# A change to a kernel

A Trainium2 kernel in raw Bass. Each change is traced through the code before it is run; then its result is given, and at the end why.

## The inputs

From the reference program:

~~~python
kernel_name = 'mk_gnn_preln_d2_gnn_r64_96c50f'
~~~

The reference program's inputs, by name, type and shape:

~~~text
x: float32 [50000, 128]
src: int32 [12500]
dst: int32 [12500]
edge_attr_128: float32 [12500, 128]
edge_weight1: float32 [12500, 1]
L0_gnn_W_in: float32 [128, 128]
L0_gnn_b_in: float32 [128]
L0_gnn_Wq: float32 [2, 128, 128]
L0_gnn_bq: float32 [2, 128]
L0_gnn_Wk: float32 [2, 128, 128]
L0_gnn_bk: float32 [2, 128]
L0_gnn_Wv: float32 [2, 128, 128]
L0_gnn_bv: float32 [2, 128]
L0_gnn_We: float32 [2, 1, 128]
L0_gnn_Wskip: float32 [2, 128, 128]
L0_gnn_bskip: float32 [2, 128]
L0_gnn_Wbeta: float32 [2, 384, 1]
L0_gnn_bn_gamma: float32 [2, 128]
L0_gnn_bn_beta: float32 [2, 128]
L1_gnn_u: float32 [64, 128]
L1_gnn_W1a: float32 [256, 256]
L1_gnn_b1a: float32 [256]
L1_gnn_W1b: float32 [256, 128]
L1_gnn_b1b: float32 [128]
L1_gnn_W2a: float32 [384, 256]
L1_gnn_b2a: float32 [256]
L1_gnn_W2b: float32 [256, 128]
L1_gnn_b2b: float32 [128]
~~~

## The kernel

This version passes the check below. Parts that the changes do not touch are left out, as marked.

~~~python
from collections import namedtuple
from contextlib import ExitStack, contextmanager
import concourse.bass as bass
from concourse import mybir
ALU = mybir.AluOpType
ACT = mybir.ActivationFunctionType
F32 = mybir.dt.float32
I32 = mybir.dt.int32
NODES, EDGES, D, HEADS, LAYERS = 50000, 12500, 128, 4, 2
HD = D // HEADS
TILE, TILES = 125, 4
CH = TILE * TILES
NCHUNK, ECHUNK = NODES // CH, EDGES // CH
# ... lines 14 to 21 left out
def made(k):
    return k + AHEAD + 1
def pipeline(eng, n, unroll, stages, peel=0):
    head = max(lag for lag, _ in stages) + peel
    turns = (n - head) // unroll
    def peeled(t):
        for lag, stage in stages:
            if 0 <= t - lag < n:
                stage(t - lag, (t - lag) % unroll, (t - lag) // unroll)
    for t in range(head):
        peeled(t)
    with eng.Fori(0, turns) as i:
        for s in range(unroll):
            for lag, stage in stages:
                d = head + s - lag
                stage(unroll * i + d, d % unroll, i + d // unroll)
    for t in range(head + unroll * turns, n + head - peel):
        peeled(t)
@contextmanager
def phase(nc, name, also=()):
# ... lines 42 to 50 left out
    with ExitStack() as ctx:
        yield Group(
            sb=lambda n, s, d=F32: ctx.enter_context(nc.sbuf_tensor(f"{name}_{n}", s, d)),
            ps=lambda n, s=(128, 512): ctx.enter_context(nc.psum_tensor(f"{name}_{n}", list(s), F32)),
            stage=lambda n: sem(n, AHEAD),
            count=lambda n: sem(n),
            loaded=lambda n, u: [sem(f"{n}{s}") for s in range(u)],
            stored=lambda n, u: [sem(f"{n}{s}", 16) for s in range(u)],
# ... lines 59 to 62 left out
def hold(sp, seen, sem, value):
    sp.wait_ge(sem, value)
    sp.sem_inc(seen, 1)
def rows_of(table, row0):
    return table[bass.ds(row0, CH), :].rearrange("(p j) f -> p (j f)", j=TILES)
def cols_of(table, col0, n=CH):
    return table[:, bass.ds(col0, n)]
# ... lines 70 to 78 left out
def flat(buf, q):
    return buf[:, q].rearrange("p j f -> p (j f)")
def tile_cols(t, j, ordered):
    return t[:, j:CH:TILES] if ordered else t[:, j * TILE:(j + 1) * TILE]
def by_tile(ps):
    return ps[:, 0:CH].rearrange("f (j p) -> f j p", j=TILES)
def in_order(t, ordered):
    return t.rearrange("f (p j) -> f j p", j=TILES) if ordered else t.rearrange("f (j p) -> f j p", j=TILES)
def prepare(nc, a, w, scratch, early):
    with phase(nc, "prep") as ph, nc.Block() as block:
        loaded, ones_made, pool_made = ph.count("loaded"), ph.count("ones_made"), ph.count("pool_made")
# ... lines 90 to 106 left out
        def _(sp):
            def load(dst, src):
# ... lines 109 to 130 left out
        def _(act):
            def load(dst, src):
# ... lines 133 to 202 left out
        def _(pe):
            pe.wait_ge(loaded, all_loaded)
            pe.wait_ge(ones_made, 8)
            for l in range(LAYERS):
                last = pe.transpose(ps[:, l * D:(l + 1) * D], w.Wskip[:, l], w.ident[:])
# ... lines 208 to 212 left out
            for h in range(2):
                last = pe.matmul(psg[:, 300 + h:301 + h], w2u[:, h * 128:(h + 1) * 128], ucol[:], start=True, stop=True)
            last.then_inc(pe_made, 1)
def norm_stats(dve, x, st, stats_made):
    for j in range(x.shape[1]):
        last = dve.bn_stats(st[:, j], x[:, j])
    last.then_inc(stats_made, 1)
def norm_aggr(dve, st, mv, stats_seen, aggr_made):
    dve.sem_inc(stats_seen, 1)
    for j in range(st.shape[1]):
        last = dve.bn_aggr(mv[:, j], st[:, j])
# ... lines 224 to 226 left out
def norm_relu(act, xn, x, rstd, nb, sem):
    for j in range(x.shape[1]):
        last = act.activation(xn[:, j], x[:, j], ACT.Relu, bias=nb[:, j:j + 1], scale=rstd[:, j:j + 1])
    last.then_inc(sem, 1)
def to_T(pe, ps, rows, ident, sem):
    for j in range(TILES):
        last = pe.transpose(ps[:, j * TILE:(j + 1) * TILE], rows[:, j], ident[0:TILE, 0:TILE])
    last.then_inc(sem, 1)
def to_rows(pe, ps, t, ident, ordered, sem):
    for j in range(TILES):
        last = pe.transpose(ps[0:TILE, j * D:(j + 1) * D], tile_cols(t, j, ordered), ident[:])
    last.then_inc(sem, 1)
def first_layer_in(nc, a, w, scratch, early):
    U, X, DST, SRC, BY_ACT = 6, 18, 4, 5, (0, 2)
    chunks = NCHUNK + 2 * ECHUNK
    rounds = chunks // U
    with phase(nc, "first", (early.written, early.flagged)) as ph:
        index = ph.sb("index", [TILE, 2, 2, TILES], I32)
        x = ph.sb("x", [TILE, X, TILES, D])
        xn = ph.sb("xn", [TILE, 2, TILES, D])
        st = ph.sb("st", [TILE, 2, TILES, 6])
        mv = ph.sb("mv", [TILE, 2, U * TILES, 2])
        rstd, nb = (ph.sb(n, [TILE, 2, U * TILES]) for n in ("rstd", "nb"))
        ve, half_bits, guess_bits = ph.sb("ve", [TILE, U * TILES]), ph.sb("half_bits", [TILE, U * TILES], I32), ph.sb("guess_bits", [TILE, U * TILES], I32)
        root, part = ph.sb("root", [TILE, 2, U * TILES]), ph.sb("part", [TILE, 2, U * TILES])
        h0, sig = ph.sb("h0", [128, 2, CH]), ph.sb("sig", [128, 2, CH])
        h1, y = ph.sb("h1", [128, U, CH]), ph.sb("y", [128, U, CH])
        cont, ywn = ph.sb("cont", [128, 2, CH]), ph.sb("ywn", [128, CH])
        psT, psW, psX, psZ = ([ph.ps(f"{n}{s}") for s in range(2)] for n in ("psT", "psW", "psX", "psZ"))
        x_loaded = ph.loaded("x_loaded", X)
# ... lines 257 to 277 left out
        with nc.Block() as block:
            @block.sync
            def _(sp):
                ph.start(sp)
                def load(k):
# ... lines 283 to 285 left out
                def load_index(k):
# ... lines 287 to 324 left out
            def _(pool):
                def fetch(k):
# ... lines 327 to 329 left out
                    end, half = (q - 2) // 2, q % 2
# ... lines 331 to 341 left out
            def _(dve):
# ... lines 343 to 348 left out
                def stats(k):
# ... lines 350 to 352 left out
                def aggr(k):
# ... lines 354 to 363 left out
                def newton(i):
                    def step(k):
                        if k % U != U - 1:
                            return
                        s = k // U % 2
                        guess = root[:, i - 1] if i else guess_bits[:].bitcast(F32)
                        after(dve.tensor_tensor(part[:, 0], ve[:], guess, ALU.mult))
                        after(dve.scalar_tensor_tensor(out=part[:, 1], in0=part[:, 0], scalar=-0.5, in1=guess, op0=ALU.mult, op1=ALU.mult))
                        if i == 2:
                            dve.wait_ge(m.xn, made(k - 2 * U))
                        after(dve.scalar_tensor_tensor(out=rstd[:, s] if i == 2 else root[:, i], in0=part[:, 1], scalar=1.5, in1=guess,
                                                       op0=ALU.add, op1=ALU.mult))
                        if i == 2:
                            dve.scalar_tensor_tensor(out=nb[:, s], in0=mv[:, s, :, 0], scalar=-1.0, in1=rstd[:, s],
                                                     op0=ALU.mult, op1=ALU.mult).then_inc(m.nb, 1)
# ... lines 379 to 397 left out
                def ystats(k):
# ... lines 399 to 414 left out
            def _(pe):
                def turn(k):
# ... lines 417 to 433 left out
            def _(act):
                def make_xn(k):
# ... lines 436 to 498 left out
def dense_second(nc, a, w, scratch):
    U = 8
    with phase(nc, "second") as ph:
# ... lines 502 to 506 left out
        sig = ph.sb("sig", [128, 2, CH])
# ... lines 508 to 523 left out
        def edges(stage, unit=4):
            def step(k, q, r):
                if q % unit == 0:
                    stage(2 * r + q // unit, q // unit, r)
            return step
        with nc.Block() as block:
            @block.sync
            def _(sp):
                ph.start(sp)
                sp.dma_start(src[:], a["src"].rearrange("(p t) -> p t", t=NCHUNK)).then_inc(src_loaded, 16)
                def load(t, q, r):
# ... lines 535 to 606 left out
            def _(dve):
# ... lines 608 to 624 left out
                def ystats(k, q, r):
                    dve.wait_ge(m.y, made(k))
                    dve.bn_stats(w.ystats[:, bass.ds(k * 6, 6)], y[:, q]).then_inc(m.ystats, 1)
                def spread(c, s, r):
# ... lines 629 to 656 left out
            def _(pe):
                def turn(k, q, r):
# ... lines 659 to 674 left out
def dense_last(nc, a, w, scratch, out):
    U = 8
    with phase(nc, "last") as ph:
# ... lines 678 to 683 left out
        xn = ph.sb("xn", [TILE, 2, TILES, D])
# ... lines 685 to 687 left out
        rstd = ph.sb("rstd", [TILE, 4, TILES])
        nb = ph.sb("nb", [TILE, 4, TILES])
        g = ph.sb("g", [128, 2, CH])
        hid = ph.sb("hid", [128, 4, 2, CH])
        o = ph.sb("o", [TILE, U, TILES, D])
        psR = [ph.ps(f"psR{s}") for s in range(2)]
        psT, psE = ph.ps("psT"), ph.ps("psE")
        psH = [ph.ps(f"psH{h}") for h in range(2)]
        psO = [ph.ps(f"psO{s}") for s in range(2)]
        y_loaded, x_loaded = ph.loaded("y_loaded", 4), ph.loaded("x_loaded", 4)
# ... lines 698 to 706 left out
        def edges(stage, unit=4):
            def step(k, q, r):
                if q % unit == 0:
                    stage(2 * r + q // unit, q // unit, r)
            return step
        with nc.Block() as block:
            @block.sync
            def _(sp):
                ph.start(sp)
                def load(t, q, r):
                    hold(sp, ph.seen, m.bn, made(2 * t + 1 - U))
                    sp.dma_start(pair_cols(yin, q), cols_of(scratch.yT, t * 2 * CH, 2 * CH)).then_inc(y_loaded[q], 16)
# ... lines 719 to 731 left out
                def load_edges(c, s, r):
                    hold(sp, ph.seen, e.rows, made(c - 2))
                    sp.dma_start(eyn[:, s], cols_of(scratch.ydT, e_col(c))).then_inc(e_loaded[s], 16)
                    sp.dma_start(ehd[:, s], cols_of(scratch.hdT, e_col(c))).then_inc(e_loaded[s], 16)
                    sp.dma_start(flat(exd, s), rows_of(scratch.xd, e_col(c))).then_inc(e_loaded[s], 16)
# ... lines 737 to 740 left out
                for s in range(2):
                    sp.wait_ge(e_stored[s], 16 + 32 * len(range(s, ECHUNK, 2)))
# ... lines 743 to 746 left out
            def _(act):
                def bn(k, q, r):
                    act.wait_ge(y_loaded[q // 2], 16 * r + 16)
                    act.wait_ge(m.turned, made(k - 2))
                    act.activation(act1[:, q % 2], yin[:, q], ACT.Relu, bias=w.bn[:, 1:2], scale=w.bn[:, 0:1]).then_inc(m.bn, 1)
                def make_xn(k, q, r):
                    act.wait_ge(m.nb, made(k))
                    act.wait_ge(m.xT, made(k - 2))
                    norm_relu(act, xn[:, q % 2], x1[:, q], rstd[:, q % 4], nb[:, q % 4], m.xn)
                def make_g(k, q, r):
                    act.wait_ge(m.xT, made(k))
                    act.wait_ge(m.hidden, made(k - 2))
                    act.activation(g[:, q % 2], psT[:, 0:CH], ACT.Identity).then_inc(m.g, 1)
                def make_hid0(k, q, r):
                    act.wait_ge(m.hidden, made(k))
                    act.wait_ge(m.o_ps, made(k - 4))
                    act.activation(hid[:, q % 4, 0], psH[0][:, 0:CH], ACT.Relu, bias=w.b2u[:, 0:1]).then_inc(m.hid0, 1)
                def edges_bn(c, s, r):
                    act.wait_ge(e_loaded[s], 48 * r + 48)
                    act.wait_ge(e.h3, made(c - 2))
                    act.activation(eact[:, s], eyn[:, s], ACT.Relu, bias=w.bn[:, 1:2], scale=w.bn_neg[:]).then_inc(e.bn, 1)
                pipeline(act, NCHUNK, U, [(9, make_hid0), (7, make_g), (5, make_xn), (0, bn), (3, edges(edges_bn))])
            @block.gpsimd
            def _(pool):
                def add_h2(k, q, r):
                    pool.wait_ge(x_loaded[q // 2], 64 * r + 64)
                    pool.wait_ge(m.x1, made(k - 4))
                    pool.tensor_tensor(xh[:, q % 4], xin[:, q], hin[:, q], ALU.add).then_inc(m.xh, 1)
                def make_rstd(k, q, r):
                    pool.wait_ge(m.aggr, made(k))
                    pool.wait_ge(m.xn, made(k - 4))
                    pool.tensor_tensor(ve[:, q % 4], mv[:, q % 4, :, 1], w.eps[0:TILE, 0:TILES], ALU.add).then_inc(m.eps, 1)
                    pool.wait_ge(m.eps, made(k))
                    pool.tensor_tensor(rstd[:, q % 4], ve[:, q % 4], w.power[0:TILE, 0:TILES], ALU.pow).then_inc(m.rstd, 1)
                def add_bias(k, q, r):
# ... lines 782 to 786 left out
            def _(dve):
                def make_x1(k, q, r):
# ... lines 789 to 793 left out
                    dve.tensor_tensor(flat(x1, q), psR[q % 2][0:TILE], flat(xh, q % 4), ALU.add).then_inc(m.x1, 1)
                def stats(k, q, r):
                    dve.wait_ge(m.x1, made(k))
                    dve.wait_ge(m.aggr, made(k - 4))
                    norm_stats(dve, x1[:, q], st[:, q % 4], m.stats)
                def aggr(k, q, r):
                    dve.wait_ge(m.stats, made(k))
                    dve.wait_ge(m.xn, made(k - 4))
                    norm_aggr(dve, st[:, q % 4], mv[:, q % 4], m.seen, m.aggr)
                def bias(k, q, r):
                    dve.wait_ge(m.rstd, made(k))
                    dve.wait_ge(m.xn, made(k - 4))
                    norm_bias(dve, nb[:, q % 4], mv[:, q % 4], rstd[:, q % 4], m.nb)
                def make_hid1(k, q, r):
                    dve.wait_ge(m.hidden, made(k))
                    dve.wait_ge(m.o_ps, made(k - 4))
                    dve.tensor_scalar(hid[:, q % 4, 1], psH[1][:, 0:CH], w.b2u[:, 1:2], 0.0, ALU.add, ALU.max).then_inc(m.hid1, 1)
                def make_o(k, q, r):
# ... lines 812 to 815 left out
                    dve.tensor_tensor(flat(o, q), psO[q % 2][0:TILE], flat(x1b, q), ALU.add).then_inc(m.o, 1)
# ... lines 817 to 820 left out
                def edges_rows(c, s, r):
                    dve.wait_ge(e.turned, made(c))
                    dve.wait_ge(e_stored[s], 32 * r + 16)
                    dve.tensor_tensor(flat(erows, s), psE[0:TILE], flat(exd, s), ALU.add).then_inc(e.rows, 1)
                pipeline(dve, NCHUNK, U, [(4, edges(edges_h3)), (6, edges(edges_rows)), (9, make_hid1), (4, bias), (2, make_x1), (11, make_o), (2, stats), (2, aggr)])
            @block.tensor
            def _(pe):
                def turn(k, q, r):
                    pe.wait_ge(m.bn, made(k))
                    pe.wait_ge(m.x1, made(k - 2))
                    to_rows(pe, psR[q % 2], act1[:, q % 2], w.ident, False, m.turned)
                def turn_back(k, q, r):
                    pe.wait_ge(m.xn, made(k))
                    pe.wait_ge(m.g, made(k - 1))
                    to_T(pe, psT, xn[:, q % 2], w.ident, m.xT)
                def hidden(k, q, r):
                    pe.wait_ge(m.g, made(k))
                    pe.wait_ge(m.hid0, made(k - 1))
                    pe.wait_ge(m.hid1, made(k - 1))
                    for h in range(2):
                        last = pe.matmul(psH[h][:, 0:CH], w.W2a[:, 0, h * 128:(h + 1) * 128], g[:, q % 2], start=True, stop=True)
                    last.then_inc(m.hidden, 1)
                def output(k, q, r):
                    pe.wait_ge(m.hid0, made(k))
                    pe.wait_ge(m.hid1, made(k))
                    pe.wait_ge(m.o, made(k - 2))
                    for j in range(TILES):
                        for h in range(2):
                            last = pe.matmul(psO[q % 2][0:TILE, j * D:(j + 1) * D], tile_cols(hid[:, q % 4, h], j, False), w.W2b[:, h],
                                             start=(h == 0), stop=(h == 1))
                    last.then_inc(m.o_ps, 1)
                def turn_edges(c, s, r):
                    pe.wait_ge(e.h3, made(c))
                    pe.wait_ge(e.rows, made(c - 1))
                    to_rows(pe, psE, eh3[:, s], w.ident, True, e.turned)
                pipeline(pe, NCHUNK, U, [(5, edges(turn_edges)), (1, turn), (8, hidden), (6, turn_back), (10, output)])
def by_edge(t):
    return t.rearrange("f (p j) -> f j p", j=TILES)
# ... lines 859 to 870 left out
def steps(n, stages):
    for t in range(min(0, min(lag for lag, _ in stages)), n + max(lag for lag, _ in stages)):
        for lag, stage in stages:
            if 0 <= t - lag < n:
                stage(t - lag)
def weight_row(a, k):
    return a["edge_weight1"][k * CH:(k + 1) * CH, :].rearrange("e o -> o e")
def compact_flags(scratch):
    t = scratch.ct[0:1, 0:CH + 1]
    return bass.AP(t.tensor, t.offset, [[CH, ECHUNK], [1, CH + 1]])
# ... lines 881 to 884 left out
def attention(nc, a, w, scratch, l):
    U, C = 4, ECHUNK
    with phase(nc, f"att{l}") as ph:
        hd, hs = ph.sb("hd", [128, C, CH]), ph.sb("hs", [128, C, CH])
        ew = ph.sb("ew", [1, U, CH])
        qs, prod = ph.sb("qs", [128, 2, CH]), ph.sb("prod", [128, 2, CH])
        sel = ph.sb("sel", [128, C, 128])
# ... lines 892 to 895 left out
        fwd, bwd, run, ex, wt = (ph.sb(n, [128, CH]) for n in ("fwd", "bwd", "run", "ex", "wt"))
# ... lines 897 to 899 left out
        vs, pv = qs, prod
        ewb = run_cont[:, :, 0:CH]
        o, sig, dx = (ph.sb(n, [128, 2, CH]) for n in ("o", "sig", "dx"))
        yn = ph.sb("yn", [128, U, CH])
        kj = dx
        bank = [ph.ps(f"bank{i}") for i in range(8)]
        psQ, psK, psS, psT = bank[0:2], bank[2:4], bank[4], bank[5]
        psV, psB = bank[0:2], bank[2:4]
        psX, psZ = [bank[4], bank[6]], [bank[5], bank[7]]
        in_loaded, ew_loaded, ewb_loaded, cont_loaded = (ph.loaded(n, U) for n in ("in_loaded", "ew_loaded", "ewb_loaded", "cont_loaded"))
        win_loaded, made_first = ph.count("win_loaded"), ph.count("made_first")
        idx = ph.sb("idx", [TILE, C, TILES], I32)
        idx_loaded, moved = ph.loaded("idx_loaded", U), ph.loaded("moved", U)
        if l == 0:
# ... lines 914 to 921 stand in the diff
        loads = 32 if l == 0 else 16
        LAST = C - 1
        with nc.Block() as block:
            @block.sync
            def _(sp):
                ph.start(sp)
                sp.wait_ge(made_first, 1)
                for h in range(HEADS):
                    sp.dma_start(cont[32 * h:32 * h + C], compact_flags(scratch)).then_inc(win_loaded, 16)
                def load_index(k):
                    q = k % U
                    if k >= U:
                        hold(sp, ph.seen, idx_loaded[q], 16 * (k // U))
                    sp.dma_start(idx[:, k], index_slot(scratch.src_row if l else scratch.end_index, k * CH)).then_inc(idx_loaded[q], 16)
                def load(k):
                    q = k % U
                    if k >= U:
                        hold(sp, ph.seen, in_loaded[q], loads * (k // U))
# ... lines 940 to 945 stand in the diff
                    sp.dma_start(ewb[:, q], weight_row(a, k).to_broadcast([128, CH])).then_inc(ewb_loaded[q], 16)
                def load_weight(k):
                    q = k % U
                    hold(sp, ph.seen, m.v, made(k - U))
                    sp.dma_start(ew[:, q], weight_row(a, k)).then_inc(ew_loaded[q], 16)
                def load_cont(k):
                    q = k % U
                    hold(sp, ph.seen, m.yn, made(k - U))
                    if k < U:
                        hold(sp, ph.seen, m.kj, made(LAST))
                    sp.dma_start(run_cont[:, q], cont_window(scratch, k * CH)).then_inc(cont_loaded[q], 16)
                def store(k):
# ... lines 958 to 964 stand in the diff
                steps(C, [(0, load_weight), (0, load_cont), (4, store)])
# ... lines 966 to 971 stand in the diff
                    pe.wait_ge(moved[k % U], 16 * TILES * (k // U + 1))
                    pe.wait_ge(m.hs, made(k - 1))
                    to_T(pe, psT, rows[:, k % U], w.ident, m.xT)
                def query_key(k):
                    s = k % 2
                    pe.wait_ge(in_loaded[k % U], loads * (k // U + 1))
                    if l == 1:
                        pe.wait_ge(m.hs, made(k))
                    pe.wait_ge(m.qs, made(k - 2))
# ... lines 981 to 986 stand in the diff
                def value(k):
                    if k < 2:
                        pe.wait_ge(m.kj, made(LAST))
                        pe.wait_ge(m.qs, made(LAST))
                    pe.wait_ge(ew_loaded[k % U], 16 * (k // U + 1))
                    pe.wait_ge(m.vs, made(k - 2))
                    pe.matmul(psV[k % 2][:, 0:CH], w.Wv[:, l], hs[:, k], start=True, stop=False)
                    pe.matmul(psV[k % 2][:, 0:CH], w.We[:, l], ew[:, k % U], start=False, stop=True).then_inc(m.v, 1)
                def spread(k):
                    pe.wait_ge(m.weight, made(0))
                    pe.wait_ge(m.pv, made(k - 2))
                    pe.matmul(psB[k % 2][:, 0:CH], sel[:, k], wt[:], start=True, stop=True).then_inc(m.spread, 1)
                def skip(k):
                    pe.wait_ge(m.dx, made(k - 2))
                    pe.wait_ge(m.sig, made(k - 2))
                    pe.matmul(psX[k % 2][:, 0:CH], w.Wskip[:, l], hd[:, k], start=True, stop=True)
                    pe.matmul(psZ[k % 2][:, 0:CH], w.gate_h[:, l], hd[:, k], start=True, stop=False).then_inc(m.xz, 1)
# ... lines 1004 to 1010 stand in the diff
                pool.memset(cont[:], 0.0).then_inc(made_first, 1)
                if l == 0:
                    pool.iota(er[:], [[CH, C], [1, TILES], [0, MAPW]], base=NODES, channel_multiplier=TILES).then_inc(made_first, 1)
                    pool.wait_ge(made_first, 2)
                def fetch(k):
                    q = k % U
                    pool.wait_ge(idx_loaded[q], 16 * (k // U) + 16)
                    pool.wait_ge(m.xT, made(k - U))
                    gather(pool, ph.seen, rows[:, q], scratch.h2, idx[:, k], moved[q])
                def scatter(k):
                    q = k % U
                    pool.wait_ge(idx_loaded[q], 16 * (k // U) + 16)
                    scatter_ends(pool, ph.seen, scratch.node_map, er[:, k], idx[:, k], moved[q])
                steps(C, [(0, fetch if l else scatter)])
            @block.scalar
            def _(act):
                def source(k):
                    act.wait_ge(m.xT, made(k))
                    act.activation(by_edge(hs[:, k]), by_tile(psT), ACT.Identity).then_inc(m.hs, 1)
                def query(k):
# ... lines 1031 to 1036 stand in the diff
                    act.activation(vs[:, k % 2], psV[k % 2][:, 0:CH], ACT.Identity, bias=w.bv[:, l:l + 1]).then_inc(m.vs, 1)
                def gate(k):
# ... lines 1039 to 1045 stand in the diff
            @block.vector
            def _(dve):
                n = 0
                def after(ins):
                    nonlocal n
                    n += 1
                    ins.then_inc(compact, 1)
                    dve.wait_ge(compact, n)
                def product(k):
                    s = k % 2
                    dve.wait_ge(ewb_loaded[k % U], 16 * (k // U + 1))
                    dve.wait_ge(m.qk, made(k))
                    dve.scalar_tensor_tensor(out=kj[:, s], in0=ewb[:, k % U], scalar=w.We_col[:, l:l + 1], in1=psK[s][:, 0:CH],
                                             op0=ALU.mult, op1=ALU.add).then_inc(m.kj, 1)
                    dve.wait_ge(m.kj, made(k))
                    dve.wait_ge(m.qs, made(k))
                    dve.wait_ge(m.score, made(k - 2))
                    dve.scalar_tensor_tensor(out=prod[:, s], in0=kj[:, s], scalar=w.bk[:, l:l + 1], in1=qs[:, s],
                                             op0=ALU.add, op1=ALU.mult).then_inc(m.prod, 1)
# ... lines 1065 to 1089 left out
                for z, none in ((zmax, -BIG), (zsum, 0.0)):
                    dve.memset(z[:, 0, 31:32], none)
                    last = dve.memset(z[:, 1, 0:1], none)
                after(last)
                after(dve.tensor_tensor(ind[:], w.ident[:, 0:32], w.ident[:, 32:64], ALU.add))
                after(dve.tensor_tensor(ind[:], ind[:], w.ident[:, 64:96], ALU.add))
                after(dve.tensor_tensor(ind[:], ind[:], w.ident[:, 96:128], ALU.add))
                after(dve.tensor_tensor(sel[:], w.blocks[:].rearrange("p (o m) -> p o m", o=1).to_broadcast([128, C, 128]),
                                        ind[:, 0:C].rearrange("p (c o) -> p c o", o=1).to_broadcast([128, C, 128]), ALU.mult))
# ... lines 1099 to 1104 left out
                steps(C, [(0, product)])
                score = psS[:, 0:CH]
                dve.wait_ge(m.score, made(LAST))
                if l == 1:
                    dve.wait_ge(rcnt_stored, 16)
                after(dve.tensor_tensor_scan(fwd[:], apart[:, 0:CH], score, -BIG, ALU.add, ALU.max))
# ... lines 1111 to 1115 left out
                dve.tensor_tensor(run[:], score, run[:], ALU.subtract).then_inc(shifted, 1)
# ... lines 1117 to 1125 left out
                dve.tensor_tensor(wt[:], ex[:], bwd[:], ALU.mult).then_inc(m.weight, 1)
                def weigh(k):
                    s = k % 2
                    dve.wait_ge(m.spread, made(k))
                    dve.wait_ge(m.vs, made(k))
                    dve.tensor_tensor(pv[:, s], psB[s][:, 0:CH], vs[:, s], ALU.mult).then_inc(m.pv, 1)
                def total(k):
                    s, q = k % 2, k % U
                    dve.wait_ge(cont_loaded[q], 16 * (k // U + 1))
                    dve.wait_ge(m.gated, made(k - 2))
                    dve.wait_ge(m.pv, made(k))
                    dve.wait_ge(m.o, made(k - 1))
                    dve.tensor_tensor_scan(o[:, s], run_cont[:, q, 0:CH], pv[:, s], o[:, 1 - s, CH - 1:CH] if k else 0.0,
                                           ALU.mult, ALU.add).then_inc(m.o, 1)
                def combine(k):
                    s, q = k % 2, k % U
                    dve.wait_ge(m.xz, made(k))
                    dve.wait_ge(m.o, made(k))
                    dve.scalar_tensor_tensor(out=dx[:, s], in0=psX[s][:, 0:CH], scalar=w.bskip[:, l:l + 1], in1=o[:, s],
                                             op0=ALU.add, op1=ALU.subtract).then_inc(m.dx, 1)
                    dve.wait_ge(m.sig, made(k))
                    dve.wait_ge(m.dx, made(k))
                    dve.tensor_tensor(dx[:, s], sig[:, s], dx[:, s], ALU.mult).then_inc(m.gx, 1)
                    dve.wait_ge(m.gx, made(k))
                    dve.tensor_tensor(dx[:, s], dx[:, s], o[:, s], ALU.add).then_inc(m.y, 1)
                    dve.wait_ge(m.y, made(k))
                    dve.wait_ge(yn_stored[q], 16 * (k // U) + 16)
                    dve.wait_ge(m.ystats, made(k - U))
                    dve.scalar_tensor_tensor(out=yn[:, q], in0=run_cont[:, q, 1:CH + 1], scalar=-1.0, in1=dx[:, s], op0=ALU.add, op1=ALU.mult).then_inc(m.yn, 1)
                    dve.wait_ge(m.yn, made(k))
                    dve.bn_stats(w.ends[:, k * 6:k * 6 + 6], yn[:, q]).then_inc(m.ystats, 1)
                steps(C, [(0, weigh), (0, total), (1, combine)])
def edge_last(nc, a, w, scratch, out):
    U = 4
    N2 = 2 * TILES
    with phase(nc, "elast") as ph:
# ... lines 1162 to 1177 stand in the diff
        psT = [ph.ps(f"psT{s}") for s in range(2)]
# ... lines 1179 to 1188 stand in the diff
        with nc.Block() as block:
            @block.sync
            def _(sp):
                ph.start(sp)
                def load(k, q, r):
                    hold(sp, ph.seen, m.stats, made(k - U))
                    sp.dma_start(si[:, q], index_slot(scratch.src_row, k * CH)).then_inc(idx_loaded[q], 16)
                    hold(sp, ph.seen, m.xb, made(k - U))
# ... lines 1197 to 1204 stand in the diff
                    sp.dma_start(rcnt[:, q], run_row(scratch.rcnt, k * CH)).then_inc(run_loaded[q], 16)
                def load_ends(k, q, r):
                    if not (isinstance(r, int) and r == 0):
                        hold(sp, ph.seen, placed[q], per * r)
                    sp.dma_start(ends[:, q], index_slot(scratch.end_index, k * CH)).then_inc(ends_loaded[q], 16)
                pipeline(sp, ECHUNK, U, [(0, load), (1, load_attr), (2, load_run), (5, load_ends)], peel=U)
            @block.gpsimd
            def _(pool):
                def fetch(k, q, r):
                    pool.wait_ge(idx_loaded[q], 16 * r + 16)
                    pool.wait_ge(m.xn, made(k - U))
                    gather(pool, ph.seen, x[:, q, TILES:N2], scratch.x1, si[:, q], moved[q])
                def place(k, q, r):
                    pool.wait_ge(ends_loaded[q], 16 * r + 16)
                    pool.wait_ge(m.o, made(k))
                    scatter_ends(pool, ph.seen, out, o[:, q], ends[:, q], placed[q])
                pipeline(pool, ECHUNK, U, [(0, fetch), (7, place)], peel=U)
                for q in range(U):
                    pool.wait_ge(placed[q], per * len(range(q, ECHUNK, U)))
            @block.vector
            def _(dve):
                dve.memset(tot[:, 1, CH - 1:CH], 0.0).then_inc(m.init, 1)
                dve.wait_ge(m.init, made(0))
                def stats(k, q, r):
                    dve.wait_ge(moved[q], per * r + per)
                    dve.wait_ge(x_loaded[q], 16 * r + 16)
                    dve.wait_ge(m.aggr, made(k - U))
                    norm_stats(dve, x[:, q], st[:, q], m.stats)
                def aggr(k, q, r):
                    dve.wait_ge(m.stats, made(k))
                    dve.wait_ge(m.xn, made(k - U))
                    norm_aggr(dve, st[:, q], mv[:, q], m.aggr_seen, m.aggr)
                def bias(k, q, r):
                    dve.wait_ge(m.sd, made(k))
                    dve.wait_ge(m.xn, made(k - U))
# ... lines 1240 to 1249 stand in the diff
                    dve.tensor_tensor(xb[:, q], x[:, q, 0:TILES], w.b2b[:].rearrange("p (o f) -> p o f", o=1).to_broadcast([TILE, TILES, D]), ALU.add).then_inc(m.xb, 1)
                def total(k, q, r):
                    s = q % 2
                    dve.wait_ge(m.msg, made(k))
                    dve.wait_ge(m.tot, made(k - 1))
                    dve.wait_ge(run_loaded[q], 32 * r + 32)
                    dve.tensor_tensor_scan(tot[:, s], cont[:, q], msg[:, s], tot[:, 1 - s, CH - 1:CH], ALU.mult, ALU.add).then_inc(m.tot, 1)
                    dve.wait_ge(m.tot, made(k))
                    dve.wait_ge(m.hidden2, made(k - 2))
                    dve.tensor_tensor(mean[:, s], tot[:, s], rcnt[:, q], ALU.mult).then_inc(m.mean, 1)
                def half2(k, q, r):
                    dve.wait_ge(m.hidden2, made(k))
                    dve.wait_ge(m.o_ps, made(k - 2))
                    dve.tensor_scalar(hid2[:, q % 2, 1], psG[1][:, 0:CH], w.b2u[:, 1:2], 0.0, ALU.add, ALU.max).then_inc(m.hid21, 1)
                def output(k, q, r):
                    dve.wait_ge(m.o_ps, made(k))
                    dve.wait_ge(m.xb, made(k))
# ... lines 1267 to 1278 stand in the diff
                    last.then_inc(m.xT, 1)
                def message(k, q, r):
                    pe.wait_ge(m.hid0, made(k))
                    pe.wait_ge(m.hid1, made(k))
                    pe.wait_ge(m.msg, made(k - 1))
                    pe.matmul(psM[:, 0:CH], w.W1b[:, 0], hid[:, q % 2, 0], start=True, stop=False)
                    pe.matmul(psM[:, 0:CH], w.W1b[:, 1], hid[:, q % 2, 1], start=False, stop=True).then_inc(m.psm, 1)
                def output(k, q, r):
                    pe.wait_ge(m.hid20, made(k))
                    pe.wait_ge(m.hid21, made(k))
                    pe.wait_ge(m.o, made(k - 1))
                    for j in range(TILES):
                        for h in range(2):
# ... lines 1292 to 1310 stand in the diff
                    pe.wait_ge(m.hid20, made(k - 1))
                    pe.wait_ge(m.hid21, made(k - 1))
                    for h in range(2):
# ... lines 1314 to 1320 stand in the diff
                    act.wait_ge(m.aggr, made(k))
                    act.wait_ge(m.xn, made(k - U))
                    act.activation(sd[:, q], mv[:, q, :, 1], ACT.Sqrt, bias=w.eps[0:TILE, 0:1]).then_inc(m.sd, 1)
                def make_xn(k, q, r):
                    act.wait_ge(m.nb, made(k))
                    act.wait_ge(m.xT, made(k - 2))
                    norm_relu(act, xn[:, q % 2], x[:, q], rstd[:, q], nb[:, q], m.xn)
                def make_g(k, q, r):
                    act.wait_ge(m.xT, made(k))
                    act.wait_ge(m.hidden2, made(k - U))
                    act.activation(by_edge(g[:, q, 0]), by_tile(psT[0]), ACT.Identity)
                    act.activation(by_edge(g[:, q, 1]), by_tile(psT[1]), ACT.Identity).then_inc(m.g, 1)
                def make_msg(k, q, r):
# ... lines 1334 to 1352 stand in the diff
        ct=dram("ct", (1, EDGES + 1)), rcnt=dram("rcnt", (1, EDGES)), end_index=dram("end_index", (EDGES,), I32),
        node_map=dram("node_map", (NODES, MAPW), I32),
        src_row=dram("src_row", (EDGES,), I32),
        hT=dram("hT", (128, NODES)), yT=dram("yT", (128, NODES)),
# ... lines 1357 to 1363 stand in the diff
        w = Group(
            W_in=sb("W_in", [128, D]), Wq=sb("Wq", [128, L, D]), Wk=sb("Wk", [128, L, D]), Wv=sb("Wv", [128, L, D]),
            Wskip=sb("Wskip", [128, L, D]), We=sb("We", [1, L, D]), We_col=sb("We_col", [128, L]), gate_h=sb("gate_h", [128, L, D]),
            gate_out=sb("gate_out", [128, L, D]), heads=sb("heads", [128, D + 32]), blocks=sb("blocks", [128, D]), ident=sb("ident", [128, 128]),
            W1a=sb("W1a", [128, 2, 256]), W1b=sb("W1b", [128, 2, D]), W2a=sb("W2a", [128, 2, 256]),
            W2b=sb("W2b", [128, 2, D]), b_in=sb("b_in", [128, 1]), bq=sb("bq", [128, L]), bk=sb("bk", [128, L]),
            bv=sb("bv", [128, L]), bskip=sb("bskip", [128, L]), gamma=sb("gamma", [128, L]), beta=sb("beta", [128, L]),
            gate_b=sb("gate_b", [128, L]), gate_bh=sb("gate_bh", [128, L]), b1a=sb("b1a", [128, 2]),
            b1b=sb("b1b", [128, 1]), b2u=sb("b2u", [128, 2]), b2b=sb("b2b", [TILE, D]),
            power=sb("power", [128, 2 * TILES]), eps=sb("eps", [128, 2 * TILES]), two=sb("two", [128, 1]),
            ystats=sb("ystats", [128, 6 * NCHUNK]), ends=sb("ends", [128, 6 * ECHUNK]), wends=sb("wends", [128, 6 * ECHUNK]),
            bn=sb("bn", [128, 2]), bn_neg=sb("bn_neg", [128, 1]))
        with ExitStack() as opening:
            kept = lambda n, s, d=I32: opening.enter_context(nc.sbuf_tensor(n, s, d))
            early = Group(cont=kept("flags", [ECHUNK, CH + 1], F32), endi=kept("endi", [ECHUNK, CH]),
# ... lines 1379 to 1389 left out
_INS = ['x', 'src', 'dst', 'edge_attr_128', 'edge_weight1', 'L0_gnn_W_in', 'L0_gnn_b_in', 'L0_gnn_Wq', 'L0_gnn_bq',
# ... lines 1391 to 1407 left out
~~~

## The check

Each version is built for the chip and then run in the instruction-level simulator with its race detector on. The run must end, and the outputs must be finite and agree with the reference within bounds. A version can fail by a data race, a semaphore race, a deadlock, NaN or inf, wrong values, a read of memory that it has not written, or a refusal by the build. The simulator fills memory that was never written with NaN and refuses most reads of bytes that still belong to an earlier tile. The race detector takes semaphore waits and drains, with what follows from them, as order. Queue order serves between TensorE's matmuls and transposes, except in the row-tile case below; on another engine it does not order a compute instruction's write after an earlier compute instruction's read, whatever the distance. It also counts as data races, when nothing orders them, two engines on one PSUM bank and 32-partition quadrant, reads included; two matmuls from different row tiles of one tiling mode into one bank and quadrant; and two Pool instructions in which different Q7 cores both read or both write the same 16 partitions, the cores being counted from each operand's start partition. A wait on an engine's compute instruction covers its earlier compute instructions. Most reads of SBUF or PSUM bytes last written under another tensor's name are refused, padding included.

## Change 1, to the kernel above

~~~diff
--- before.py
+++ after.py
@@ -914,8 +914,12 @@
             er = ph.sb("er", [TILE, C, TILES, MAPW], I32)
         else:
             rows = ph.sb("rows", [TILE, U, TILES, D])
+            eT, eh = wt, (o, sig)
+            ea = yn[0:TILE].rearrange("p u e -> p (u e)")[:, 0:2 * TILES * D].rearrange("p (s j f) -> p s j f", s=2, j=TILES)
+            ea_loaded, eh_stored = ph.loaded("ea_loaded", 2), ph.stored("eh_stored", 2)
+            psA, psP = bank[6], bank[7]
         yn_stored = ph.stored("yn_stored", U)
-        names = "xT hs qk qs kj prod score weight spread v vs pv o xz gated sig dx gx y yn ystats"
+        names = "eaT eT eh0 eh1 attr0 attr1 xT hs qk qs kj prod score weight spread v vs pv o xz gated sig dx gx y yn ystats"
         m = Group(**{n: ph.stage(n + "_made") for n in names.split()})
         compact, shifted, exps_made = (ph.count(n) for n in ("compact_step", "shifted", "exps_made"))
         counted, rcnt_stored = ph.count("counted"), ph.count("rcnt_stored")
@@ -940,6 +944,13 @@
                     sp.dma_start(hd[:, k], cols_of(scratch.hdT, k * CH)).then_inc(in_loaded[q], 16)
                     if l == 0:
                         sp.dma_start(hs[:, k], cols_of(scratch.hsT, k * CH)).then_inc(in_loaded[q], 16)
+                def load_attr(k):
+                    hold(sp, ph.seen, m.eaT, made(k - 2))
+                    sp.dma_start(flat(ea, k % 2), rows_of(a["edge_attr_128"], k * CH)).then_inc(ea_loaded[k % 2], 16)
+                def store_attr(k):
+                    hold(sp, ph.seen, m.eh1, made(k))
+                    for h in range(2):
+                        sp.dma_start(cols_of(scratch.ehT[h], k * CH), eh[h][:, k % 2]).then_inc(eh_stored[k % 2], 16)
                 def load_weights_wide(k):
                     q = k % U
                     hold(sp, ph.seen, m.kj, made(k - U))
@@ -958,7 +969,7 @@
                     q = k % U
                     hold(sp, ph.seen, m.yn, made(k))
                     sp.dma_start(cols_of(scratch.ydT, k * CH), yn[:, q]).then_inc(yn_stored[q], 16)
-                steps(C, [(0, load_index), (0, load), (0, load_weights_wide)])
+                steps(C, [(0, load_index), (0, load), (0, load_weights_wide)] + [(0, load_attr), (5, store_attr)] * l)
                 if l == 1:
                     sp.wait_ge(counted, 1)
                     sp.dma_start(scratch.rcnt.rearrange("o (c e) -> (o c) e", e=CH), bwd[0:C]).then_inc(rcnt_stored, 16)
@@ -966,6 +977,9 @@
                 for q in range(U):
                     sp.wait_ge(yn_stored[q], 16 + 16 * len(range(q, C, U)))
                     sp.wait_ge(moved[q], 16 * TILES * len(range(q, C, U)))
+                if l == 1:
+                    for s in range(2):
+                        sp.wait_ge(eh_stored[s], 16 + 32 * len(range(s, C, 2)))
             @block.tensor
             def _(pe):
                 def turn(k):
@@ -981,6 +995,16 @@
                     pe.wait_ge(m.kj, made(k - 2))
                     pe.matmul(psQ[s][:, 0:CH], w.Wq[:, l], hd[:, k], start=True, stop=True)
                     pe.matmul(psK[s][:, 0:CH], w.Wk[:, l], hs[:, k], start=True, stop=True).then_inc(m.qk, 1)
+                def turn_attr(k):
+                    pe.wait_ge(ea_loaded[k % 2], 16 * (k // 2 + 1))
+                    pe.wait_ge(m.eT, made(k - 1))
+                    to_T(pe, psA, ea[:, k % 2], w.ident, m.eaT)
+                def attr_part(h):
+                    def step(k):
+                        pe.wait_ge(m.eT, made(k))
+                        pe.wait_ge(m.eh1 if h == 0 else m.eh0, made(k - 1 + h))
+                        pe.matmul(psP[:, 0:CH], w.W1a[:, 1, h * 128:(h + 1) * 128], eT[:], start=True, stop=True).then_inc(m.attr1 if h else m.attr0, 1)
+                    return step
                 def score(k):
                     pe.wait_ge(m.prod, made(k))
                     pe.matmul(psS[:, 0:CH], w.heads[:, 31 - k:159 - k], prod[:, k % 2], start=(k == 0), stop=(k == LAST)).then_inc(m.score, 1)
@@ -1004,7 +1028,10 @@
                 def gate(k):
                     pe.wait_ge(m.o, made(k))
                     pe.matmul(psZ[k % 2][:, 0:CH], w.gate_out[:, l], o[:, k % 2], start=False, stop=True).then_inc(m.gated, 1)
-                steps(C, [(0, turn)] * l + [(l, query_key), (l + 1, score)])
+                if l == 1:
+                    steps(C, [(0, turn), (0, turn_attr), (1, attr_part(0)), (1, query_key), (1, attr_part(1)), (2, score)])
+                else:
+                    steps(C, [(0, query_key), (1, score)])
                 steps(C, [(0, value), (0, spread), (1, skip), (1, gate)])
             @block.gpsimd
             def _(pool):
@@ -1031,6 +1058,16 @@
                     act.wait_ge(m.qk, made(k))
                     act.wait_ge(m.prod, made(k - 2))
                     act.activation(qs[:, k % 2], psQ[k % 2][:, 0:CH], ACT.Identity, bias=w.bq[:, l:l + 1]).then_inc(m.qs, 1)
+                def attr_T(k):
+                    act.wait_ge(m.eaT, made(k))
+                    act.wait_ge(m.attr1, made(k - 1))
+                    act.activation(by_edge(eT[:]), by_tile(psA), ACT.Identity).then_inc(m.eT, 1)
+                def attr_out(h):
+                    def step(k):
+                        act.wait_ge(m.attr1 if h else m.attr0, made(k))
+                        act.wait_ge(eh_stored[k % 2], 32 * (k // 2) + 16)
+                        act.activation(eh[h][:, k % 2], psP[:, 0:CH], ACT.Identity, bias=w.b1a[:, h:h + 1]).then_inc(m.eh1 if h else m.eh0, 1)
+                    return step
                 def value(k):
                     act.wait_ge(m.v, made(k))
                     act.wait_ge(m.pv, made(k - 2))
@@ -1039,7 +1076,10 @@
                     act.wait_ge(m.gated, made(k))
                     act.wait_ge(m.gx, made(k - 2))
                     act.activation(sig[:, k % 2], psZ[k % 2][:, 0:CH], ACT.Sigmoid, bias=w.gate_b[:, l:l + 1]).then_inc(m.sig, 1)
-                steps(C, [(0, source)] * l + [(l, query)])
+                if l == 1:
+                    steps(C, [(0, source), (0, attr_T), (1, attr_out(0)), (1, query), (1, attr_out(1))])
+                else:
+                    steps(C, [(0, query)])
                 act.wait_ge(shifted, 1)
                 act.activation(ex[:], run[:], ACT.Exp).then_inc(exps_made, 1)
                 steps(C, [(0, value), (1, gate)])
@@ -1162,16 +1202,15 @@
         si, ends = (ph.sb(n, [TILE, U, TILES], I32) for n in ("si", "ends"))
         x = ph.sb("x", [TILE, U, N2, D])
         xb = ph.sb("xb", [TILE, U, TILES, D])
-        ea = ph.sb("ea", [TILE, U, TILES, D])
+        eh = ph.sb("eh", [128, U, 2, CH])
         xn = ph.sb("xn", [TILE, 2, N2, D])
         st = ph.sb("st", [TILE, U, N2, 6])
         mv = ph.sb("mv", [TILE, U, N2, 2])
         sd = ph.sb("sd", [TILE, U, N2])
         rstd, nb = ph.sb("rstd", [TILE, U, N2]), ph.sb("nb", [TILE, U, N2])
         g = ph.sb("g", [128, U, 2, CH])
-        eT = ph.sb("eT", [128, 2, CH])
         cont, rcnt = ph.sb("cont", [128, U, CH]), ph.sb("rcnt", [128, U, CH])
-        hid, hid2 = ph.sb("hid", [128, 2, 2, CH]), ph.sb("hid2", [128, 2, 2, CH])
+        pre, hid, hid2 = ph.sb("pre", [128, 2, 2, CH]), ph.sb("hid", [128, 2, 2, CH]), ph.sb("hid2", [128, 2, 2, CH])
         msg, tot = (ph.sb(n, [128, 2, CH]) for n in ("msg", "tot"))
         mean = ph.sb("mean", [128, 2, CH])
         o = ph.sb("o", [TILE, U, TILES, D])
@@ -1179,10 +1218,10 @@
         psH = [ph.ps(f"psH{s}") for s in range(2)]
         psG = [ph.ps(f"psG{s}") for s in range(2)]
         psM, psO = ph.ps("psM"), ph.ps("psO")
-        idx_loaded, ends_loaded, x_loaded, ea_loaded, run_loaded = (
-            ph.loaded(n, U) for n in ("idx_loaded", "ends_loaded", "x_loaded", "ea_loaded", "run_loaded"))
+        idx_loaded, ends_loaded, x_loaded, eh_loaded, run_loaded = (
+            ph.loaded(n, U) for n in ("idx_loaded", "ends_loaded", "x_loaded", "eh_loaded", "run_loaded"))
         moved, placed = ph.loaded("moved", U), ph.loaded("placed", U)
-        names = ("xb stats aggr_seen aggr sd rstd nb xn xT g eaT eT hid0 hid1 hidden psm msg tot mean "
+        names = ("xb stats aggr_seen aggr sd rstd nb xn xT g pre0 pre1 hid0 hid1 hidden psm msg tot mean "
                  "hidden2 hid20 hid21 o_ps o init")
         m = Group(**{n: ph.stage(n + "_made") for n in names.split()})
         per = 16 * TILES
@@ -1197,8 +1236,9 @@
                     hold(sp, ph.seen, m.xn, made(k - U))
                     sp.dma_start(x[:, q, 0:TILES].rearrange("p j f -> p (j f)"), rows_of(scratch.x1, NODES + k * CH)).then_inc(x_loaded[q], 16)
                 def load_attr(k, q, r):
-                    hold(sp, ph.seen, m.eaT, made(k - U))
-                    sp.dma_start(flat(ea, q), rows_of(a["edge_attr_128"], k * CH)).then_inc(ea_loaded[q], 16)
+                    hold(sp, ph.seen, m.pre1, made(k - U))
+                    for h in range(2):
+                        sp.dma_start(eh[:, q, h], cols_of(scratch.ehT[h], k * CH)).then_inc(eh_loaded[q], 16)
                 def load_run(k, q, r):
                     hold(sp, ph.seen, m.mean, made(k - U))
                     sp.dma_start(cont[:, q], run_row(scratch.ct, k * CH)).then_inc(run_loaded[q], 16)
@@ -1240,10 +1280,13 @@
                     dve.reciprocal(rstd[:, q], sd[:, q]).then_inc(m.rstd, 1)
                     dve.wait_ge(m.rstd, made(k))
                     norm_bias(dve, nb[:, q], mv[:, q], rstd[:, q], m.nb)
-                def half(k, q, r):
+                def add_attr(k, q, r):
                     dve.wait_ge(m.hidden, made(k))
-                    dve.wait_ge(m.psm, made(k - 2))
-                    dve.tensor_scalar(hid[:, q % 2, 1], psH[1][:, 0:CH], w.b1a[:, 1:2], 0.0, ALU.add, ALU.max).then_inc(m.hid1, 1)
+                    dve.wait_ge(eh_loaded[q], 32 * r + 32)
+                    dve.wait_ge(m.hid0, made(k - 2))
+                    dve.tensor_tensor(pre[:, q % 2, 0], psH[0][:, 0:CH], eh[:, q, 0], ALU.add).then_inc(m.pre0, 1)
+                    dve.wait_ge(m.hid1, made(k - 2))
+                    dve.tensor_tensor(pre[:, q % 2, 1], psH[1][:, 0:CH], eh[:, q, 1], ALU.add).then_inc(m.pre1, 1)
                 def add_bias(k, q, r):
                     dve.wait_ge(x_loaded[q], 16 * r + 16)
                     dve.wait_ge(m.o, made(k - U))
@@ -1267,12 +1310,12 @@
                     if not (isinstance(r, int) and r == 0):
                         dve.wait_ge(placed[q], per * r)
                     dve.tensor_tensor(flat(o, q), psO[0:TILE], flat(xb, q), ALU.add).then_inc(m.o, 1)
-                pipeline(dve, ECHUNK, U, [(2, bias), (0, stats), (0, aggr), (6, output), (3, add_bias), (4, total), (5, half2), (3, half)], peel=U)
+                pipeline(dve, ECHUNK, U, [(2, bias), (0, stats), (0, aggr), (6, output), (3, add_bias), (4, total), (5, half2), (3, add_attr)], peel=U)
             @block.tensor
             def _(pe):
                 def turn(k, q, r):
                     pe.wait_ge(m.xn, made(k))
-                    pe.wait_ge(m.eT, made(k - 1))
+                    pe.wait_ge(m.g, made(k - 1))
                     for j in range(TILES):
                         for s in range(2):
                             last = pe.transpose(psT[s][:, j * TILE:(j + 1) * TILE], xn[:, q % 2, s * TILES + j], w.ident[0:TILE, 0:TILE])
@@ -1292,19 +1335,12 @@
                             last = pe.matmul(psO[0:TILE, j * D:(j + 1) * D], tile_cols(hid2[:, q % 2, h], j, True), w.W2b[:, h],
                                              start=(h == 0), stop=(h == 1))
                     last.then_inc(m.o_ps, 1)
-                def turn_attr(k, q, r):
-                    pe.wait_ge(ea_loaded[q], 16 * r + 16)
+                def hidden(k, q, r):
                     pe.wait_ge(m.g, made(k))
-                    for j in range(TILES):
-                        last = pe.transpose(psT[0][:, j * TILE:(j + 1) * TILE], ea[:, q, j], w.ident[0:TILE, 0:TILE])
-                    last.then_inc(m.eaT, 1)
-                def hidden(k, q, r):
-                    pe.wait_ge(m.eT, made(k))
-                    pe.wait_ge(m.hid0, made(k - 1))
-                    pe.wait_ge(m.hid1, made(k - 1))
+                    pe.wait_ge(m.pre0, made(k - 1))
+                    pe.wait_ge(m.pre1, made(k - 1))
                     for h in range(2):
-                        pe.matmul(psH[h][:, 0:CH], w.W1a[:, 0, h * 128:(h + 1) * 128], g[:, q, 1], start=True, stop=False)
-                        last = pe.matmul(psH[h][:, 0:CH], w.W1a[:, 1, h * 128:(h + 1) * 128], eT[:, q % 2], start=False, stop=True)
+                        last = pe.matmul(psH[h][:, 0:CH], w.W1a[:, 0, h * 128:(h + 1) * 128], g[:, q, 1], start=True, stop=True)
                     last.then_inc(m.hidden, 1)
                 def hidden2(k, q, r):
                     pe.wait_ge(m.mean, made(k))
@@ -1314,7 +1350,7 @@
                         pe.matmul(psG[h][:, 0:CH], w.W2a[:, 0, h * 128:(h + 1) * 128], g[:, q, 0], start=True, stop=False)
                         last = pe.matmul(psG[h][:, 0:CH], w.W2a[:, 1, h * 128:(h + 1) * 128], mean[:, q % 2], start=False, stop=True)
                     last.then_inc(m.hidden2, 1)
-                pipeline(pe, ECHUNK, U, [(3, turn), (6, output), (4, message), (3, turn_attr), (5, hidden2), (3, hidden)])
+                pipeline(pe, ECHUNK, U, [(3, turn), (6, output), (4, message), (5, hidden2), (3, hidden)])
             @block.scalar
             def _(act):
                 def deviation(k, q, r):
@@ -1334,19 +1370,17 @@
                     act.wait_ge(m.psm, made(k))
                     act.wait_ge(m.tot, made(k - 2))
                     act.activation(msg[:, q % 2], psM[:, 0:CH], ACT.Identity, bias=w.b1b[:, 0:1]).then_inc(m.msg, 1)
-                def make_eT(k, q, r):
-                    act.wait_ge(m.eaT, made(k))
-                    act.wait_ge(m.hidden, made(k - 2))
-                    act.activation(by_edge(eT[:, q % 2]), by_tile(psT[0]), ACT.Identity).then_inc(m.eT, 1)
-                def half(k, q, r):
-                    act.wait_ge(m.hidden, made(k))
+                def halves(k, q, r):
+                    act.wait_ge(m.pre0, made(k))
                     act.wait_ge(m.psm, made(k - 2))
-                    act.activation(hid[:, q % 2, 0], psH[0][:, 0:CH], ACT.Relu, bias=w.b1a[:, 0:1]).then_inc(m.hid0, 1)
+                    act.activation(hid[:, q % 2, 0], pre[:, q % 2, 0], ACT.Relu).then_inc(m.hid0, 1)
+                    act.wait_ge(m.pre1, made(k))
+                    act.activation(hid[:, q % 2, 1], pre[:, q % 2, 1], ACT.Relu).then_inc(m.hid1, 1)
                 def half2(k, q, r):
                     act.wait_ge(m.hidden2, made(k))
                     act.wait_ge(m.o_ps, made(k - 2))
                     act.activation(hid2[:, q % 2, 0], psG[0][:, 0:CH], ACT.Relu, bias=w.b2u[:, 0:1]).then_inc(m.hid20, 1)
-                pipeline(act, ECHUNK, U, [(3, make_g), (2, make_xn), (4, make_msg), (3, make_eT), (5, half2), (3, half), (1, deviation)])
+                pipeline(act, ECHUNK, U, [(3, make_g), (2, make_xn), (4, make_msg), (5, half2), (3, halves), (1, deviation)])
 def program(nc, a, out):
     dram = lambda n, s, d=F32: nc.dram_tensor(n, s, d, kind="Internal").ap()
     scratch = Group(
@@ -1357,7 +1391,7 @@
         h2=dram("h2_rows", (NODES + EDGES, D)), x1=dram("x1_rows", (NODES + EDGES, D)),
         xd=dram("xd_rows", (EDGES, D)), x1d=dram("x1d_rows", (EDGES, D)),
         hdT=dram("hdT", (128, EDGES)), hsT=dram("hsT", (128, EDGES)), ydT=dram("ydT", (128, EDGES)),
-        ywT=dram("ywT", (128, EDGES)))
+        ywT=dram("ywT", (128, EDGES)), ehT=[dram(f"ehT{h}", (128, EDGES)) for h in range(2)])
     with ExitStack() as ctx:
         sb = lambda n, s, d=F32: ctx.enter_context(nc.sbuf_tensor(n, s, d))
         L = LAYERS
~~~

### Trace

1. The hunks in the diff's order:
 - Attention setup, l = 1: `eT` is `wt`; `eh` is `(o, sig)`; `ea` is a view of `yn`; `psA, psP` are `bank[6], bank[7]`. New semaphores are `ea_loaded`, `eh_stored` and six stages `eaT eT eh0 eh1 attr0 attr1`.
 - SP: `load_attr` (lag 0) and `store_attr` (lag 5) are added, with final waits on `eh_stored`.
 - PE: `turn_attr`, `attr_part(0)` and `attr_part(1)` join the first `steps` call.
 - ACT: `attr_T`, `attr_out(0)` and `attr_out(1)` join its first `steps` call.
 - `edge_last`: `ea`, `eT`, `turn_attr`, `make_eT` and the DVE `half` go. `eh`, `pre`, `add_attr` and `halves` come, and `hidden` loses its second accumulating matmul.
 - Scratch: two DRAM tensors `ehT0` and `ehT1`, each (128, EDGES).

2. Shapes. C = ECHUNK = 12500/500 = 25 and LAST = 24. `yn` has 4 x 500 = 2000 columns, and the `ea` view takes 2*4*128 = 1024 of them on 125 partitions, so it fits and keeps the name `yn`. `to_T` into `psA` writes 4 x 125 = 500 fp32 columns, inside one 2 KiB bank. `eT[:]` is [128, 500], and as moving operand it gives 500 output columns. `by_edge(eT[:])` against `by_tile(psA)` is the same form as `source` uses. Operands are legal.

3. Semaphore base. `stage=lambda n: sem(n, AHEAD)` and `made(k)` returns `k + AHEAD + 1`. A stage starts at AHEAD, so `made(-1)` is met at once and `made(0)` needs one increment.

4. `ea` loads. `load_attr(k)` holds for `m.eaT` at `made(k - 2)`, so slot k%2 is rewritten only after `turn_attr(k-2)`. PE waits for `16 * (k // 2 + 1)`: 16 at k = 0 and 1, 32 at k = 2, 208 at k = 24. One DMA of 16 per use matches. This closes.

5. `eh_stored` starts at 16. ACT waits for `32 * (k // 2) + 16`: 16 at k = 0, 48 at k = 2, after two DMAs of 16. SP's final values are 16 + 32*13 = 432 and 16 + 32*12 = 400. The counts agree.

6. Does the PE/ACT exchange over the single buffer `eT` and the single bank `psP` progress? PE's list is `(0, turn), (0, turn_attr), (1, attr_part(0)), (1, query_key), (1, attr_part(1)), (2, score)`. ACT's list is `(0, source), (0, attr_T), (1, attr_out(0)), (1, query), (1, attr_out(1))`. `steps` walks the list in order for each t.

 Trip t = 0: PE runs `turn(0)` and `turn_attr(0)`, whose `m.eT` wait is `made(-1)`, free. ACT runs `source(0)`, then `attr_T(0)`, which waits for `m.eaT` `made(0)` (given) and `m.attr1` `made(-1)` (free). It writes `eT` and increments `m.eT`.

 Trip t = 1 on PE: `turn(1)` waits for `m.hs` `made(0)`, given by `source(0)`. `turn_attr(1)` waits for `m.eT` `made(0)`, given. `attr_part(0)(0)` waits for `m.eT` `made(0)` and `m.eh1` `made(-1)`; it runs and increments `m.attr0`. `query_key(0)` waits for its loads and `m.hs` `made(0)`, and runs. `attr_part(1)(0)` waits for `m.eh0` at `made(k - 1 + h)` = `made(0)`.

 Trip t = 1 on ACT: `source(1)` runs. `attr_T(1)` then meets `act.wait_ge(m.attr1, made(k - 1))` = `made(0)`.

7. Who gives those two increments? `m.attr1` is incremented only by `attr_part(1)`, first at k = 0, and that instruction is held for `m.eh0` `made(0)`. `m.eh0` is incremented only by `attr_out(0)`, first at k = 0, which ACT issues at t = 1 after `attr_T(1)`. ACT stands at `attr_T(1)`, so `attr_out(0)(0)` is never reached. The cycle is `attr_T(1)` -> `attr1(0)` -> `attr_part(1)(0)` -> `eh0(0)` -> `attr_out(0)(0)` -> behind `attr_T(1)`.

8. Could either queue step past its wait? ACT is strict FIFO by the Trainium skill's PSUM page, and `attr_T(1)` precedes `attr_out(0)(0)` in its stream. On PE the skill's TensorE page allows only LDWEIGHTS to be pulled ahead, and the matmuls stay in program order; no reordering supplies `eh0`. Neither AHEAD nor a semaphore's initial value helps, since each `made(0)` needs one real increment. The cycle depends on no timing.

9. Remaining attention aliases. `wt` is rewritten by DVE after `m.score` `made(LAST)`. `score(24)` is issued at t = 26, behind `attr_part(1)(24)` at t = 25, so the `eT` reads are covered. `bank[7]` is rewritten by `skip(1)`, behind `spread(0)`'s wait on `m.weight`. `wt` is made from `ex`, which ACT computes after `attr_out(1)(24)`. The DVE wait on `exps_made` lies in left-out lines, so this rests on an unseen line.

10. `o` and `sig` reuse. `store_attr(24)` reads `o[:, 0]` and `sig[:, 0]` by DMA. `total(0)` writes `o[:, 0]` and `gate(0)` writes `sig[:, 0]`, and neither waits on `eh_stored`. Only SP's closing loop waits for 432. `total(0)` does wait for `cont_loaded[0]`, a later DMA of the same queue, but the skill's DMA page says completion is not FIFO per issuing engine. So a write-after-read is left unordered. It would come only after the first `steps` loops finish.

11. `edge_last`. `add_attr(k)` waits for `m.hidden` and for `eh_loaded[q]` at `32 * r + 32`, matching two DMAs of 16. `pre` slots are freed by `m.hid0` and `m.hid1` at `made(k - 2)`. `psH` is read only by DVE, and `hidden(k)` waits for `pre0` and `pre1` at `made(k - 1)`. `halves(k)` waits for `m.psm` `made(k - 2)` before rewriting `hid`. `turn(k)` waits for `m.g` `made(k - 1)`, which covers both ACT reads of `psT`. In trip t, `make_g(t-3)`, `hidden(t-3)`, `add_attr(t-3)` and `halves(t-3)` form a chain, and `message(t-4)` needs only the earlier trip's `hid0`, `hid1` and `msg`. No cycle appears here. Space changes by +16000 +8000 -8192 -4000 = +11808 bytes per partition; the total cannot be formed because of left-out tiles.

12. Weighing. The unordered reuse of `o` and `sig` in step 10 is a real gap, but it lies beyond a point that layer 1 never reaches. The cycle in step 7 closes at t = 1 of layer 1's first loop, on every schedule, and the printed lines hold all of it. The forecast is a hang, with ACT at `attr_T(1)` and PE at `attr_part(1)(0)`.

Verdict before the run: it deadlocks (chance of passing: 2 in 100).

### Result

The version deadlocked.

~~~text
DeadlockException: Deadlock detected!
simulate(): machine quiescent with 10 timeline(s) still parked — deadlock:
  Core 0: ACT waits for PE, PE waits for ACT.
  The program has branches, so an instruction said to be still to come may never run.
  Core 0: ACT is stuck at I-16659 (Activation, kernel.py:1064): att1_attr1_made (Sem142) is 20 and must be >= 21. PE I-15326 (Matmult, kernel.py:1006) would add 1, but PE is stuck at it; 24 more instructions would add to it.
  Core 0: PE is stuck at I-15326 (Matmult, kernel.py:1006): att1_eh0_made (Sem139) is 20 and must be >= 21. ACT I-16662 (Activation, kernel.py:1069) would add 1, but comes 2 instructions after I-16659, where ACT is stuck; 24 more instructions would add to it.
  Core 0: PL is stuck at I-16350 (EventSemaphore, just before kernel.py:864): att1_idx_loaded1 (Sem122) is 16 and must be >= 32. SP I-14706 (DMACopy, kernel.py:939) would add 16, but comes 3 instructions after I-14702, where SP is stuck; 4 more instructions would add to it.
  Core 0: SP is stuck at I-14702 (EventSemaphore, just before kernel.py:949): att1_eaT_made (Sem137) is 22 and must be >= 23. PE I-15338 (Matmult, kernel.py:233) would add 1, but comes 10 instructions after I-15326, where PE is stuck; 22 more instructions would add to it.
  Core 0: DVE is stuck at I-17217 (EventSemaphore, just before kernel.py:1103): att1_qs_made (Sem146) is 20 and must be >= 21. ACT I-16665 (Activation, kernel.py:1060) would add 1, but comes 4 instructi
~~~

## Trying a fix

Step 7 found this cycle: line 1064 is `attr_T(1)` awaiting `att1_attr1_made` 21, and line 1006 is `attr_part(1)(0)` awaiting `att1_eh0_made` 21; both stand at 20. ACT must drain chunk k-1 before `attr_T(k)`. Step 10's unordered `eh` reuse also needs a wait, in `total`.

~~~diff
--- before.py
+++ after.py
@@ -1078,5 +1078,5 @@
                     act.activation(sig[:, k % 2], psZ[k % 2][:, 0:CH], ACT.Sigmoid, bias=w.gate_b[:, l:l + 1]).then_inc(m.sig, 1)
                 if l == 1:
-                    steps(C, [(0, source), (0, attr_T), (1, attr_out(0)), (1, query), (1, attr_out(1))])
+                    steps(C, [(0, source), (1, attr_out(0)), (1, query), (1, attr_out(1)), (0, attr_T)])
                 else:
                     steps(C, [(0, query)])
@@ -1173,4 +1173,6 @@
                     s, q = k % 2, k % U
                     dve.wait_ge(cont_loaded[q], 16 * (k // U + 1))
+                    if l == 1 and k < 2:
+                        dve.wait_ge(eh_stored[s], 16 + 32 * len(range(s, C, 2)))
                     dve.wait_ge(m.gated, made(k - 2))
                     dve.wait_ge(m.pv, made(k))
~~~

In trip t, `attr_out` of chunk t-1 now precedes `attr_T(t)`, and `turn_attr(t)` needs only `eT` of chunk t-1, so the ring opens. The new waits ask for 432 and 400, the exact final counts; `gate` inherits them through `m.o` and `m.gated`. SP issues those stores without needing `total`. The remaining risk is a left-out DVE line that uses `wt`, `o` or `yn` during the first loop. A pass is likely. Chance of passing: 85 in 100.

The patched version passed the check.

The run confirms that the build and the simulator accept both edits together, not on a chip. Moving `(0, attr_T)` last cures the cycle and keeps the change whole. "ACT must drain chunk k-1 before `attr_T(k)`" asks for more than the cycle does: only `attr_out(0)` of chunk k-1 has to stand ahead of it, since `attr1` of that chunk needs `eh0` and not `eh1`. "also needs a wait" is not proven: it likely adds more order than needed, since `cont_loaded` already follows the stores. It gives up any start of `total` ahead of their completion.

## Why change 1 failed

The rule comes from the code: an in-order queue cannot reach an increment that lies behind its own blocked wait. Before the change, ACT's lag-0 `source(k)` waited only for `m.xT`, and in `edge_last` `make_eT` had two slots and waited for chunk k-2.

A chip would hang as well (not run): the PSUM page makes ScalarE's queue strict FIFO, and the TensorE page keeps matmuls in program order.

The trace in hindsight. The forecast of a hang was right. Step 7 decided it, naming the same pair of waits; step 8 rightly closed the escape through reordering.

Step 10's "So a write-after-read is left unordered" does not follow, and step 12 repeats it as "a real gap". Within one ring a later packet's write comes after an earlier packet's read, and the semaphore increment is such a write. So `cont_loaded[0]` covers the stores' reads if that load's increments come from all 16 engines. The load is fed through `cont_window`, which is left out, so this is likely, not certain. The patched version adds its own wait there, so its pass does not settle the point.

Step 9 rested on left-out lines for `exps_made`, step 11 for the space total. The result shows the start value that step 3 left as AHEAD: 20.

To carry over. When stages that hand one buffer and one bank back and forth are added to two engines' in-order lists, walk the second trip. Check that no wait stands ahead of an instruction on the same queue that the awaited increment needs, directly or through the other engine. A wait on the previous item that needs no such instruction is harmless, as `turn_attr(k)`'s wait for `m.eT` of chunk k-1 is.
